# A change to a kernel

A Trainium2 kernel in raw Bass. Each change is traced through the code before it is run; then its result is given, and at the end why.

## The inputs

The reference program's inputs, by name, type and shape:

~~~text
L0_attn_x: float32 [4, 1024, 128]
L0_attn_Wq: float32 [128, 128]
L0_attn_bq: float32 [128]
L0_attn_Wk: float32 [128, 128]
L0_attn_bk: float32 [128]
L0_attn_Wv: float32 [128, 128]
L0_attn_bv: float32 [128]
L0_attn_Wo: float32 [128, 128]
L0_attn_bo: float32 [128]
L0_attn_beta: float32 [16]
L0_attn_t: float32 [16]
L0_attn_ln_w: float32 [128]
L0_attn_ln_b: float32 [128]
L0_ffn_gate_w: float32 [128, 8]
L0_ffn_gate_b: float32 [8]
L0_ffn_expert_w: float32 [8, 128, 128]
L0_ffn_expert_b: float32 [8, 128]
L1_attn_wq: float32 [128, 64]
L1_attn_bq: float32 [64]
L1_attn_wk: float32 [128, 64]
L1_attn_bk: float32 [64]
L1_attn_wv: float32 [128, 64]
L1_attn_bv: float32 [64]
L1_attn_wo: float32 [64, 128]
L1_attn_bo: float32 [128]
L1_ffn_Wq: float32 [128, 128]
L1_ffn_routers: float32 [255, 128]
L1_ffn_leaf_keys: float32 [256, 128]
L1_ffn_leaf_values: float32 [256, 128]
L1_ffn_Wout_w: float32 [128, 128]
L1_ffn_Wout_b: float32 [128]
~~~

## The kernel

This version passes the check below. Parts that the changes do not touch are left out, as marked.

~~~python
from contextlib import ExitStack
import concourse.bass as bass
from concourse import mybir
F32 = mybir.dt.float32
BF16 = mybir.dt.bfloat16
I32 = mybir.dt.int32
ALU = mybir.AluOpType
ACT = mybir.ActivationFunctionType
AX = mybir.AxisListType
P = 128
B, N, D = 4, 1024, 128
TB = N // P
NT = B * TB
H, DH = 16, 8
NH = B * H
TILES = NH * TB
HALF = 512
EPS = 1e-5
SIGN_OFF = 0x7FFFFFFF
E = 8
THRESHOLD = 0.1
DA = 64
DEPTH = 8
LEAVES = 2 ** DEPTH
NODES = LEAVES - 1
MASKED = -100000000000.0
PARTS = 3
TERMS = PARTS * PARTS * DH
MROW = 96
SIGMA_ROWS = 96
SLOTS = 3
LOG_LAG, EXP_LAG = 5, 6
PV_LAG = 9
TAU_LAG = 13
CHUNK = 2
SIG_RING = 12
TAU_RING = 6
GROWN_RING = 3
WHOLE, OF = TB + 2, 2 * TB
COLS = DH + 1
PAIRS = [(kind, half) for kind in range(2) for half in range(2)]
SUMS_AT = PV_LAG + TB
TURN_AT = SUMS_AT + 2
BATCH_SLOTS = H * TB
SLOTS_ALL = TILES + 22
PREPARE_AT = 24
LATER = 22
def uses():
    def project(b):
        return [("project", b, name) for name in ("h0", "h1", "q0", "k0", "q1", "k1", "v0", "v1")]
# ... lines 51 to 66 left out
def pooled(tiles):
    return tiles - (tiles + OF - 1 - WHOLE) // OF
USE, MISC = uses(), misc_turns()
ALL = 1e9
class Beside:
    def __init__(self, pieces):
        self.pieces, self.due = pieces, -1.0
# ... lines 74 to 76 left out
def known(value):
    return isinstance(value, int)
def wait(eng, signal, value):
    if not known(value) or value > 0:
        eng.wait_ge(signal, value)
def alone(eng, passed):
    eng.sem_inc(passed, 1)
# ... lines 84 to 90 left out
def build(nc, a, out):
    with ExitStack() as ctx:
        def sb(name, shape, dt=F32):
            return ctx.enter_context(nc.sbuf_tensor(name, shape, dt))
        w = {}
        w["ident"] = sb("ident", [P, P])
# ... lines 97 to 115 left out
        for engine in ("dve", "pool", "act", "pe"):
            w[f"{engine}_passed"] = ctx.enter_context(nc.semaphore(f"{engine}_passed"))
# ... lines 118 to 121 left out
def attend_heads(nc, a, w):
    with ExitStack() as ctx:
        def sb(name, shape, dt=F32):
            return ctx.enter_context(nc.sbuf_tensor(name, shape, dt))
        def ps(name, shape, dt=F32):
            return ctx.enter_context(nc.psum_tensor(name, shape, dt))
        def sem(name):
            return ctx.enter_context(nc.semaphore(name))
        def dram(name, shape, dt):
            return nc.dram_tensor(name, shape, dt, kind="Internal").ap()
        ident, x, f, wt, eps = w["ident"], w["x"], w["f"], w["wt"], w["eps"]
# ... lines 133 to 180 left out
        def xt(b, t):
            return x[:, b * TB + t, :]
        def xs(b, g):
            return x[:, b * TB + 4 * g:b * TB + 4 * g + 4, :]
        def bank(n):
            return ps_side[n % 2]
# ... lines 187 to 189 left out
            def load(dst, src, signal):
                sp.dma_start(dst, src).then_inc(signal, 16)
# ... lines 192 to 194 left out
            def column(name):
                return a[name].rearrange("(p o) -> p o", o=1)
            def rows_of(name):
                return a[name].partition_broadcast(P)
# ... lines 199 to 262 left out
        def _(pe):
            def take(n):
                wait(pe, side_read[n % 2], n // 2)
            def read(n):
                pe.wait_ge(side_read[n % 2], n // 2 + 1)
            def done(mm, n):
                mm.then_inc(side_ready[n % 2], 1)
            def turn_four(n, tile_of):
                take(n)
# ... lines 272 to 274 left out
            def project(b, t0):
                z0 = b
                def u(name):
                    return USE["project", b, name]
                for g in range(2):
                    yield t0 + 6 + g
                    pe.wait_ge(z_ready, 2 * z0 + g + 1)
                    turn_four(u(f"h{g}"), lambda t: h[:, 4 * g + t, :])
                for i, (g, s) in enumerate((g, s) for g in range(2) for s in range(2)):
                    n = u(f"{'qk'[s]}{g}")
                    yield t0 + 8 + i
                    if b == 0 and i == 0:
                        pe.wait_ge(wt_ready, 1)
                    read(u(f"h{g}"))
                    take(n)
                    done(pe.matmul(bank(n)[:, :], wt[:, s, :], zt[:, g * HALF:(g + 1) * HALF], start=True, stop=True), n)
                for g in range(2):
                    n = u(f"v{g}")
                    yield t0 + 18.5 + g
                    take(n)
                    for t in range(4):
                        at = (4 * g + t) * P
                        mm = pe.matmul(bank(n)[:, t * P:(t + 1) * P], zt[:, at:at + P], wt[:, 2, :], start=True, stop=True)
                    done(mm, n)
# ... lines 299 to 327 left out
            def sigma_scores(g, half):
                slot, keys = g // TB % SLOTS, slice(g % TB * P, (g % TB + 1) * P)
                wait(pe, run_ready, 2 * g - 1 + half)
                pe.matmul(ps_sig[:, half, :], kop[0:SIGMA_ROWS, slot, keys],
                          qop[0:SIGMA_ROWS, slot, half * HALF:(half + 1) * HALF], start=True, stop=True).then_inc(sig_ready, 1)
            def tau_scores(g):
                head, of = g // TB, g % TB
                if of == 0:
                    pe.wait_ge(mrow_loaded, 32 * head + 32)
                wait(pe, tau_done, g)
                for half in range(2):
                    mm = pe.matmul(ps_tau[:, half, :], kop[:, head % SLOTS, of * P:(of + 1) * P],
                                   qop[:, head % SLOTS, half * HALF:(half + 1) * HALF], start=True, stop=True)
                mm.then_inc(tau_ready, 1)
            def turn_running(head, half):
                pe.wait_ge(run_ready, 2 * TB * (head + 1) - 1 + half)
                wait(pe, misc_done, MISC[f"run{half}", head])
                for t in range(4):
                    q = half * HALF + t * P
                    mm = pe.transpose(ps_misc[:, t * P:(t + 1) * P], run[:, head % 2, q:q + P], ident[:, :])
                mm.then_inc(misc_ready, 1)
            def turn_maxima(head):
                pe.wait_ge(misc_done, MISC["max", head])
                pe.transpose(ps_misc[0:TB, 0:P], rowmax[:, :], ident[:, :]).then_inc(misc_ready, 1)
            def turn_sums(of):
                pe.wait_ge(sums_ready, of + 1)
                wait(pe, misc_done, MISC["sums", of])
                for t in range(4):
                    mm = pe.transpose(ps_misc[:, t * P:(t + 1) * P], sums[:, t * P:(t + 1) * P], ident[:, :])
                mm.then_inc(misc_ready, 1)
            def weigh(i):
                of, j = i // TB, i % TB
                if i == 0:
                    pe.wait_ge(acc_set, 1)
                if j == 0:
                    wait(pe, sums_ready, of)
                    if of % H == 0 and of < NH:
                        for g in range(2):
                            read(USE["project", of // H, f"v{g}"])
                kinds = []
                if of >= 1:
                    pe.wait_ge(tau_done, i - TB + 1)
                    kinds.append(0)
                if of < NH:
                    pe.wait_ge(sig_done, i // CHUNK + 1)
                    kinds.append(1)
                for q, (kind, half) in enumerate(PAIRS):
                    if kind in kinds:
                        weights = tau[:, (i - TB) % TAU_RING] if kind == 0 else sig[:, i % SIG_RING]
                        mm = pe.matmul(ps_acc[32 * q:32 * q + COLS, :], v[:, (of - 1 + kind) % (2 * H), j, :],
                                       weights[:, half * HALF:(half + 1) * HALF], start=j == 0, stop=j == TB - 1)
                mm.then_inc(pv_done, 1)
            beside = Beside(side())
            pe.wait_ge(ident_step, 2)
            pe.wait_ge(w_loaded, 16 * 3)
            for i in range(3):
                mm = pe.transpose(ps_tau[:, 0, i * P:(i + 1) * P], raw[:, i, :], ident[:, :])
            mm.then_inc(wt_turned, 1)
            for _ in project(0, 0):
                pass
# ... lines 388 to 415 left out
        def _(dve):
            def arrived(n):
                dve.wait_ge(side_ready[n % 2], n // 2 + 1)
            def read(n):
                dve.wait_ge(side_read[n % 2], n // 2 + 1)
            def done(ins, n):
                ins.then_inc(side_read[n % 2], 1)
            def stat(b, t):
                dve.bn_stats(stats[:, t, :], xt(b, t)).then_inc(stats_ready, 1)
            def aggregate(z0):
                dve.wait_ge(stats_ready, TB * (z0 + 1))
# ... lines 427 to 429 left out
            def take_shift(z0):
                dve.wait_ge(rstd_ready, z0 + 1)
                dve.scalar_tensor_tensor(out=shift[:, :], in0=mv[:, :, 0], scalar=-1.0, in1=rstd[:, :],
                                         op0=ALU.mult, op1=ALU.mult).then_inc(shift_ready, 1)
            def project(b, t0):
                z0 = b
                for g in range(2):
                    for t in range(4 * g, 4 * g + 4):
                        yield t0 + 0.25 * t
                        if t == 0:
                            dve.wait_ge(x_loaded[b], 32)
                        stat(b, t)
                yield t0 + 2.2
                aggregate(z0)
                yield t0 + 4
                take_shift(z0)
                for i, (g, s) in enumerate((g, s) for g in range(2) for s in range(2)):
                    n = USE["project", b, f"{'qk'[s]}{g}"]
                    yield t0 + (10, 11, 15.5, 16.2)[i]
                    dve.wait_ge(hi_ready, 4 * b + i + 1)
                    wait(dve, low_ready, 4 * b + i - 1)
                    done(dve.scalar_tensor_tensor(out=rest[:, s, :], in0=bank(n)[:, :], scalar=(bq, bk)[s][:, 0:1],
                                                  in1=parts[:, s, 0, :], op0=ALU.add, op1=ALU.subtract), n)
                for g in range(2):
                    n = USE["project", b, f"v{g}"]
                    yield t0 + 19.5 + g
                    arrived(n)
                    if b >= 2:
                        dve.wait_ge(pv_done, TB * (H * (b - 1) + 1))
                    done(dve.tensor_tensor(v[:, b % 2 * H:(b % 2 + 1) * H, 4 * g:4 * g + 4, 0:DH].rearrange("p h t d -> p t h d"),
                                           bank(n)[:, :].rearrange("p (t h d) -> p t h d", t=4, h=H),
                                           bv[:, :].rearrange("p (h d) -> p h d", h=H).unsqueeze(1)
                                           .to_broadcast([P, 4, H, DH]), ALU.add), n)
# ... lines 463 to 466 left out
            def magnitude(g, half):
                dve.wait_ge(sig_ready, 2 * g + half + 1)
                if half == 0:
                    wait(dve, pv_done, g - SIG_RING + 1)
                cols = slice(half * HALF, (half + 1) * HALF)
                dve.tensor_scalar(sig[:, g % SIG_RING, cols].bitcast(I32), ps_sig[:, half, :].bitcast(I32),
                                  SIGN_OFF, None, ALU.bitwise_and).then_inc(mag_ready, 1)
            def maximum(g, half):
                cols, of = slice(half * HALF, (half + 1) * HALF), g // TB % 2
# ... lines 476 to 484 left out
            def maxima_rows(head):
                dve.wait_ge(misc_ready, MISC["max", head] + 1)
                wait(dve, mrow_loaded, 32 * head)
                dve.tensor_scalar(mrow[:, 0, :], ps_misc[0:TB, 0:P], -1.0, None, ALU.mult).then_inc(mrow_ready, 1)
                dve.wait_ge(mrow_ready, head + 1)
                dve.scalar_tensor_tensor(out=mrow[:, 1, :], in0=ps_misc[0:TB, 0:P], scalar=-1.0, in1=mrow[:, 0, :],
                                         op0=ALU.mult, op1=ALU.subtract).then_inc(misc_done, 1)
            def take_sums(of):
                dve.wait_ge(pv_done, TB * of + TB)
# ... lines 494 to 500 left out
            def invert(of):
                dve.wait_ge(misc_ready, MISC["sums", of] + 1)
                wait(dve, norm_step, normed(of))
                dve.reciprocal(rden[:, :, :], turned[:, :, :, DH]).then_inc(norm_step, 1)
            def divide(of):
# ... lines 506 to 508 left out
                if of >= 1:
                    dve.tensor_tensor(turned[:, :, 0:2, 0:DH], turned[:, :, 0:2, 0:DH], over(0), ALU.mult).then_inc(norm_step, 1)
                else:
                    ins.then_inc(misc_done, 1)
            def complete(of):
                dve.wait_ge(norm_step, normed(of) + 2)
                dve.tensor_tensor(result(of - 1), turned[:, :, 0:2, 0:DH], result(of - 1), ALU.add).then_inc(misc_done, 1)
            beside = Beside(side())
            dve.memset(qop[64:P, :, :], 0.0).then_inc(pads_set, 1)
# ... lines 518 to 528 left out
            dve.wait_ge(b_loaded, 16 * 6)
            dve.tensor_scalar(shape[:, :, 0], beta_t[:, 0, :], float(DH) ** 0.5, None, ALU.mult).then_inc(shape_step, 1)
            dve.wait_ge(shape_step, 1)
            dve.tensor_tensor(beta_t[:, 1, :], shape[:, :, 0], beta_t[:, 1, :], ALU.mult).then_inc(shape_step, 1)
            dve.wait_ge(shape_step, 2)
            dve.tensor_tensor(shape[:, :, 1], beta_t[:, 1, :], beta_t[:, 1, :], ALU.mult).then_inc(shape_step, 1)
            for g in range(SLOTS_ALL):
                head, of = g // TB - 1, (g - TURN_AT) // TB
# ... lines 537 to 565 left out
        def _(act):
# ... lines 567 to 586 left out
            def project(b, t0):
                z0 = b
                def u(name):
                    return USE["project", b, name]
                yield t0 + 3
                take_rstd(z0)
                for g in range(2):
                    yield t0 + 5 + g
                    normal(z0, b, g)
                for g in range(2):
                    yield t0 + 7 + g
                    copy_turned(u(f"h{g}"), g)
                pairs = [(g, s) for g in range(2) for s in range(2)]
                def high(i):
                    g, s = pairs[i]
                    n = u(f"{'qk'[s]}{g}")
                    arrived(n)
                    wait(act, stored, 16 * 2 * PARTS * (2 * b + g))
                    act.activation(parts[:, s, 0, :], bank(n)[:, :], ACT.Identity, bias=(bq, bk)[s][:, 0:1]).then_inc(hi_ready, 1)
                def middle(i):
                    g, s = pairs[i]
                    read(u(f"{'qk'[s]}{g}"))
                    act.activation(parts[:, s, 1, :], rest[:, s, :], ACT.Copy).then_inc(mid_ready, 1)
                for i, at in ((0, 9), (1, 10)):
                    yield t0 + at
                    high(i)
                for i, at in ((0, 11), (1, 12)):
                    yield t0 + at
                    middle(i)
                for i, at in ((2, 14.7), (3, 15.5)):
                    yield t0 + at
                    high(i)
                for i, at in ((2, 16.5), (3, 17)):
                    yield t0 + at
                    middle(i)
# ... lines 622 to 656 left out
            def tau_weights(g):
                act.wait_ge(tau_ready, g + 1)
                wait(act, pv_done, g - TAU_RING + TB + 1 if g >= TAU_RING else 0)
                act.activation(tau[:, g % TAU_RING, :], ps_tau[:, :, :].rearrange("p h q -> p (h q)"),
                               ACT.Exp, scale=float(DH) ** -0.5).then_inc(tau_done, 1)
# ... lines 662 to 689 left out
        def _(pool):
            def project(b, t0):
                z0 = b
                for g in range(2):
                    hs = h[:, 4 * g:4 * g + 4, :]
                    yield t0 + 7 + 1.5 * g
                    pool.wait_ge(z_ready, 2 * z0 + g + 1)
                    pool.tensor_tensor(xs(b, g), xs(b, g), hs, ALU.add).then_inc(x_step, 1)
                for i, (g, s) in enumerate((g, s) for g in range(2) for s in range(2)):
                    yield t0 + (11.5, 12.2, 17, 17.6)[i]
                    pool.wait_ge(mid_ready, 4 * b + i + 1)
                    pool.tensor_tensor(parts[:, s, 2, :], rest[:, s, :], parts[:, s, 1, :], ALU.subtract).then_inc(low_ready, 1)
                for g in range(2):
                    yield t0 + 19 + g
                    pool.wait_ge(x_step, 4 * b + 2 + g)
                    pool.tensor_tensor(xs(b, g), xs(b, g), ln_b[:, :].unsqueeze(1).to_broadcast([P, 4, D]), ALU.add)\
                        .then_inc(x_step, 1)
            def side():
                for b in range(B - 1):
                    yield from project(b + 1, b * BATCH_SLOTS)
            def grow(g):
                pool.wait_ge(mag_ready, 2 * g + 2)
                wait(pool, sq_ready, pooled(max(0, g - GROWN_RING + 1)))
                alone(pool, pool_passed)
                pool.tensor_scalar(grown[:, g % GROWN_RING, :], sig[:, g % SIG_RING, :], 1.0, shape[:, g // TB % H, 0:1],
                                   ALU.mult, ALU.add).then_inc(grown_ready, 1)
            beside = Beside(side())
            pool.memset(ident[:, :], 0.0).then_inc(ident_step, 1)
            pool.wait_ge(ident_step, 1)
            pool.affine_select(out=ident[:, :], in_=ident[:, :], compare_op=ALU.not_equal, fill=1.0,
                               base=0, pattern=[[-1, P]], channel_multiplier=1).then_inc(ident_step, 1)
            pool.memset(eps[:, :], EPS).then_inc(pool_set, 1)
            pool.memset(v[:, :, :, DH:COLS], 2.0).then_inc(pool_set, 1)
            pool.memset(w["causal"][:, :], 0.0).then_inc(pool_set, 1)
            pool.wait_ge(pool_set, 3)
            pool.affine_select(out=w["causal"][:, :], in_=w["causal"][:, :], compare_op=ALU.is_ge,
                               fill=MASKED * float(DA) ** 0.5, base=0, pattern=[[-1, P]], channel_multiplier=1)\
                .then_inc(pool_set, 1)
            for _ in project(0, 0):
                pass
            pool.wait_ge(shape_step, 3)
            grow(0)
            for g in range(TILES):
                if g + 1 < TILES and (g + 1) % OF != WHOLE:
                    grow(g + 1)
                beside.upto(g)
                if g % OF == WHOLE:
                    continue
                pool.wait_ge(grown_ready, pooled(g + 1))
                t = grown[:, g % GROWN_RING, :]
                pool.tensor_tensor(sig[:, g % SIG_RING, :], t, t, ALU.mult).then_inc(sq_ready, 1)
                beside.upto(g + 0.5)
def take_stats(dve, tile_of, stats, mv, stats_ready, mv_ready, before, passed):
# ... lines 743 to 753 left out
def take_shift(dve, mv, rstd, shift, rstd_ready, shift_ready, turn):
    dve.wait_ge(rstd_ready, turn + 1)
    dve.scalar_tensor_tensor(out=shift[:, :], in0=mv[:, :, 0], scalar=-1.0, in1=rstd[:, :],
                             op0=ALU.mult, op1=ALU.mult).then_inc(shift_ready, 1)
def normal_tiles(act, w, out, tile_of, rstd, shift, shift_ready, done, turn):
    act.wait_ge(shift_ready, turn + 1)
# ... lines 760 to 763 left out
def four(rows):
    return rows[:, :].unsqueeze(1).to_broadcast([P, 4, rows.shape[-1]])
def mix_experts(nc, w):
    with ExitStack() as ctx:
        def sb(name, shape, dt=F32):
            return ctx.enter_context(nc.sbuf_tensor(name, shape, dt))
        def sem(name):
            return ctx.enter_context(nc.semaphore(name))
# ... lines 772 to 783 left out
        inv = sb("gate_inverse", [P, 2, TB])
# ... lines 785 to 788 left out
        ps_t = ctx.enter_context(nc.psum_tensor("ps_mt", [P, 2, HALF], F32))
        ps_y = ctx.enter_context(nc.psum_tensor("ps_my", [P, 2, HALF], F32))
        ps_e = ctx.enter_context(nc.psum_tensor("ps_me", [P, 2, 2, HALF], F32))
        turned, turned_read = sem("m_turned"), sem("m_turned_read")
# ... lines 793 to 799 left out
        GATE = 11
        block = ctx.enter_context(nc.Block())
        def xt(b, t):
            return w["x"][:, bass.ds(b * TB + t, 1), :].rearrange("p o d -> p (o d)")
        @block.scalar
        def _(act):
            def take_weights(b):
                wait(act, bias_ready, b * TB)
                for g in range(2):
                    act.wait_ge(turned, b * 3 * TB + (2 * TB + 4 * (g + 1)))
                    act.activation(weight_t[:, g * HALF:(g + 1) * HALF], ps_t[0:E, g, :], ACT.Copy)\
                       .then_inc(turned_read, 1)
            def take_turned(b, use, read, before):
                for g in range(2):
                    act.wait_ge(turned, b * 3 * TB + (use * TB + 4 * (g + 1)))
                    wait(act, read, before)
                    act.activation(turned_sb[:, use, g * HALF:(g + 1) * HALF], ps_t[:, g, :], ACT.Copy)\
                       .then_inc(turned_read, 1)
            def normal_and_gate(b):
                take_turned(b, 0, y_ready, b * TB)
                take_rstd(act, w, mv[:, 0], lnv[:, 0], rstd[:, 0], mv_ready[0], ln_ready[0], rstd_ready[0], b)
                take_rstd(act, w, mv[:, 1], lnv[:, 1], rstd[:, 1], mv_ready[1], ln_ready[1], rstd_ready[1], b)
                take_turned(b, 1, e_ready, b * 2 * TB)
                act.wait_ge(gate_step, b * GATE + 3)
                act.activation(prob[:, :, :], lg[:, :, :], ACT.Exp).then_inc(exp_ready, 1)
            act.preload_act_table_set("natural_log_exp_and_others")
            rounds(act, [(0, take_weights), (1, normal_and_gate)])
        @block.tensor
        def _(pe):
            def ft(b, t):
                return w["f"][:, bass.ds(b, 1), t, :, :].rearrange("p o h d -> p (o h d)")
            def project(b):
                wait(pe, turned_read, b * 6)
                for t in range(TB):
                    pe.transpose(ps_t[:, t // 4, (t % 4) * P:(t % 4 + 1) * P], ft(b, t), w["ident"][:, :]).then_inc(turned, 1)
                wait(pe, bias_added, b * 2)
                for t in range(TB):
                    if t % 4 == 0:
                        pe.wait_ge(turned_read, b * 6 + (1 + t // 4))
                    pe.matmul(ps_y[:, t // 4, (t % 4) * P:(t % 4 + 1) * P], turned_sb[:, 0, t * P:(t + 1) * P],
                              w["wt"][:, 3, :], start=True, stop=True).then_inc(y_ready, 1)
            def gate(b):
                for t in range(TB):
                    pe.wait_ge(z_ready, b * TB + (t + 1))
                    pe.transpose(ps_t[:, t // 4, (t % 4) * P:(t % 4 + 1) * P], z[:, t, :], w["ident"][:, :])\
                      .then_inc(turned, 1)
                pe.wait_ge(y_biased, b * 2 + 2)
                for t in range(TB):
                    if t % 4 == 0:
                        pe.wait_ge(turned_read, b * 6 + (3 + t // 4))
                    pe.matmul(ps_y[:, 0, t * E:(t + 1) * E], turned_sb[:, 1, t * P:(t + 1) * P], w["gate"][:, :],
                              start=True, stop=True).then_inc(gate_ready, 1)
            def experts(pair):
                def part(b):
                    for half in range(2):
                        wait(pe, e_step, b * TB * E + max(0, 2 * E * (pair - 1) + E * (half + 1)))
                        for t in (2 * pair, 2 * pair + 1):
                            pe.matmul(ps_e[:, t % 2, half, :], turned_sb[:, 1, t * P:(t + 1) * P],
                                      w["experts"][:, 4 * half:4 * half + 4, :], start=True, stop=True).then_inc(e_ready, 1)
                return part
            def biases(b):
                pe.wait_ge(gate_step, b * GATE + GATE)
                for t in range(TB):
                    pe.transpose(ps_t[0:E, t // 4, (t % 4) * P:(t % 4 + 1) * P], weight[:, t, :], w["ident"][:, :])\
                      .then_inc(turned, 1)
                for t in range(TB):
                    if t % 4 == 0:
                        pe.wait_ge(turned_read, b * 6 + (5 + t // 4))
                    pe.matmul(ps_y[:, t // 4, (t % 4) * P:(t % 4 + 1) * P], weight_t[:, t * P:(t + 1) * P],
                              w["expert_b"][:, :], start=True, stop=True).then_inc(bias_ready, 1)
            rounds(pe, [(0, experts(0)), (0, biases), (0, experts(1)), (1, project), (0, experts(2)),
                        (0, experts(3)), (1, gate)])
        @block.gpsimd
        def _(pool):
            def each(rows):
                return rows[:, :].unsqueeze(1).to_broadcast([P, TB, D])
            for b in range(B):
                xs = w["x"][:, bass.ds(b * TB, TB), :]
                pool.wait_ge(yn_ready, b * TB + TB)
                pool.wait_ge(x_ready, b)
                alone(pool, w["pool_passed"])
                pool.tensor_tensor(yn[:, :, :], yn[:, :, :], each(w["ln_w"]), ALU.mult).then_inc(x_step, 1)
                pool.wait_ge(x_step, b + 1)
                alone(pool, w["pool_passed"])
                pool.tensor_tensor(xs, xs, yn[:, :, :], ALU.add).then_inc(x_ready, 1)
        @block.vector
        def _(dve):
            def project(b):
                wait(dve, yn_ready, b * TB)
                for g in range(2):
                    dve.wait_ge(y_ready, b * TB + 4 * (g + 1))
                    dve.tensor_tensor(y[:, 4 * g:4 * g + 4, :], ps_y[:, g, :].rearrange("p (t d) -> p t d", t=4),
                                      four(w["bo"]), ALU.add).then_inc(y_biased, 1)
                dve.wait_ge(y_biased, b * 2 + 2)
                take_stats(dve, lambda t: y[:, t, :], stats[:, 0], mv[:, 0], stats_ready[0], mv_ready[0], b * TB,
                           w["dve_passed"])
                dve.wait_ge(mv_ready[0], b * TB + TB)
                dve.wait_ge(rstd_ready[0], b + 1)
                wait(dve, x_ready, b)
                for t in range(TB):
                    dve.tensor_scalar(yn[:, t, :], y[:, t, :], mv[:, 0, t, 0:1], rstd[:, 0, t:t + 1],
                                      ALU.subtract, ALU.mult).then_inc(yn_ready, 1)
            def normalise(b):
                dve.wait_ge(x_ready, b + 1)
# ... lines 904 to 908 left out
                for t in range(TB):
                    dve.tensor_scalar(z[:, t, :], xt(b, t), mv[:, 1, t, 0:1], rstd[:, 1, t:t + 1],
                                      ALU.subtract, ALU.mult).then_inc(z_ready, 1)
            def gate(b):
                step = [0]
# ... lines 914 to 934 left out
                then(dve.tensor_tensor(weight[:, :, :], kept[:, :, :], each(inv[:, 1, :]), ALU.mult))
                assert step[0] == GATE
            def experts(pair):
                def part(b):
                    done = 2 * E * pair
                    if pair == 1:
                        dve.wait_ge(bias_added, b * 2 + 2)
                    for e in range(E):
                        for t in (2 * pair, 2 * pair + 1):
                            if e > 0:
                                dve.wait_ge(e_step, b * TB * E + (done - 1))
                            if e % 4 == 0:
                                dve.wait_ge(e_ready, b * 2 * TB + (4 * pair + 2 * (e // 4) + t % 2 + 1))
                            dve.scalar_tensor_tensor(out=xt(b, t), in0=ps_e[:, t % 2, e // 4, (e % 4) * D:(e % 4 + 1) * D],
                                                     scalar=weight[:, t, e:e + 1], in1=xt(b, t),
                                                     op0=ALU.mult, op1=ALU.add).then_inc(e_step, 1)
                            done += 1
                return part
            def biases(b):
                dve.wait_ge(e_step, b * TB * E + 2 * E)
                for g in range(2):
                    dve.wait_ge(bias_ready, b * TB + 4 * (g + 1))
                    xs = w["x"][:, bass.ds(b * TB + 4 * g, 4), :]
                    dve.tensor_tensor(xs, xs, ps_y[:, g, :].rearrange("p (t d) -> p t d", t=4), ALU.add)\
                       .then_inc(bias_added, 1)
            rounds(dve, [(0, experts(0)), (0, biases), (0, experts(1)), (1, project), (0, experts(2)),
                         (1, normalise), (0, experts(3)), (1, gate)])
def attend_causal(nc, w):
    with ExitStack() as ctx:
        def sb(name, shape, dt=F32):
            return ctx.enter_context(nc.sbuf_tensor(name, shape, dt))
        def ps(name, shape, dt=F32):
            return ctx.enter_context(nc.psum_tensor(name, shape, dt))
        def sem(name):
            return ctx.enter_context(nc.semaphore(name))
        stats, mv = sb("stats_c", [P, TB, 6]), sb("mv_c", [P, TB, 2])
        lnv, rstd = sb("lnv_c", [P, TB]), sb("rstd_c", [P, TB])
        z = sb("z_c", [P, TB, D])
        zt = sb("z_turned", [P, N])
        qk = sb("qk_c", [DA, 2, N])
        v = sb("v_c", [P, TB, DA])
        top, shift = sb("top_c", [P, TB]), sb("shift_c", [P, TB])
        prob = sb("prob_c", [P, 2, N])
        total, inv = sb("total_c", [P, TB]), sb("inverse_c", [P, TB])
        prob_t = sb("prob_t", [P, 2, N])
        mixed = sb("mixed", [P, 2, DA])
        mixed_t = sb("mixed_t", [DA, 2, P])
        ps_s = ps("ps_cs", [P, 2, 2, HALF])
        ps_t = ps("ps_ct", [P, 2, HALF])
        ps_o = ps("ps_co", [P, HALF])
        ps_x = ps("ps_cx", [P, HALF])
        stats_ready, mv_ready, ln_ready, rstd_ready = sem("c_stats"), sem("c_mv"), sem("c_ln"), sem("c_rstd")
        z_ready, turned, zt_ready = sem("c_z"), sem("c_turned"), sem("c_zt")
        proj_ready, qk_ready, v_ready, v_done = sem("c_proj"), sem("c_qk"), sem("c_v"), sem("c_v_done")
        s_ready, masked, max_step = sem("c_scores"), sem("c_masked"), sem("c_max")
        exp_ready, p_turned, p_copied = sem("c_exp"), sem("c_p_turned"), sem("c_p_copied")
        o_ready, inv_ready, mixed_ready = sem("c_out"), sem("c_inverse"), sem("c_mixed")
        m_turned, m_copied, add_ready, x_done = sem("c_m_turned"), sem("c_m_copied"), sem("c_add"), sem("c_x_done")
        x_biased = sem("c_x_biased")
        EARLY = 6
        block = ctx.enter_context(nc.Block())
        def xt(b, t):
            return w["x"][:, bass.ds(b * TB + t, 1), :].rearrange("p o d -> p (o d)")
        @block.vector
        def _(dve):
            def normalise(b):
                take_stats(dve, lambda t: xt(b, t), stats, mv, stats_ready, mv_ready, b * TB, w["dve_passed"])
                dve.wait_ge(mv_ready, b * TB + TB)
                dve.wait_ge(rstd_ready, b + 1)
                wait(dve, turned, b * TB)
                for t in range(TB):
                    dve.tensor_scalar(z[:, t, :], xt(b, t), mv[:, t, 0:1], rstd[:, t:t + 1],
                                      ALU.subtract, ALU.mult).then_inc(z_ready, 1)
            def weigh(b, i):
                dve.wait_ge(exp_ready, b * TB + (i + 1))
                dve.reciprocal(inv[:, i:i + 1], total[:, i:i + 1]).then_inc(inv_ready, 1)
                dve.wait_ge(inv_ready, b * TB + (i + 1))
                dve.wait_ge(o_ready, b * TB + (i + 1))
                dve.tensor_scalar(mixed[:, i % 2, :], ps_o[:, 0:DA], inv[:, i:i + 1], None, ALU.mult)\
                   .then_inc(mixed_ready, 1)
            def add(b, i):
                dve.wait_ge(x_biased, b * 2 + (1 if i < 4 else 2))
                dve.wait_ge(add_ready, b * TB + (i + 1))
                dve.tensor_tensor(xt(b, i), xt(b, i), ps_x[:, 0:D], ALU.add).then_inc(x_done, 1)
            def turned_half(b, i, g):
                n = min(4, i + 1 - 4 * g)
                dve.wait_ge(p_turned, b * 12 + (sum(1 + (k >= 4) for k in range(i)) + (g + 1)))
                dve.tensor_copy(prob_t[:, i % 2, g * HALF:g * HALF + n * P], ps_t[:, g, 0:n * P]).then_inc(p_copied, 1)
            def steps(b, tiles):
                for i in tiles:
                    dve.wait_ge(s_ready, b * TB + (i + 1))
                    diagonal = ps_s[:, i % 2, i // 4, (i % 4) * P:(i % 4 + 1) * P]
                    dve.tensor_tensor(diagonal, diagonal, w["causal"][:, :], ALU.add).then_inc(masked, 1)
                    dve.wait_ge(masked, b * TB + (i + 1))
                    dve.tensor_reduce(top[:, i:i + 1],
                                      ps_s[:, i % 2, :, :].rearrange("p f k -> p (f k)")[:, 0:(i + 1) * P],
                                      AX.X, ALU.max).then_inc(max_step, 1)
                    dve.wait_ge(max_step, b * 2 * TB + (2 * i + 1))
                    dve.tensor_scalar(shift[:, i:i + 1], top[:, i:i + 1], -float(DA) ** -0.5, None, ALU.mult)\
                       .then_inc(max_step, 1)
                    if i >= 1:
                        for g in range(1 + (i - 1) // 4):
                            turned_half(b, i - 1, g)
                    if i >= 2:
                        weigh(b, i - 2)
                    if i >= 3:
                        add(b, i - 3)
            def begin(b):
                dve.wait_ge(v_ready, b * TB + TB)
                dve.tensor_tensor(v[:, :, :], ps_x[:, :].rearrange("p (t d) -> p t d", t=TB),
                                  w["bv1"][:, :].unsqueeze(1).to_broadcast([P, TB, DA]), ALU.add).then_inc(v_done, 1)
                steps(b, range(EARLY))
            def end(b):
                steps(b, range(EARLY, TB))
                for g in range(2):
                    turned_half(b, TB - 1, g)
                for i in (TB - 2, TB - 1):
                    weigh(b, i)
                    add(b, i - 1)
                add(b, TB - 1)
                dve.wait_ge(x_done, b * TB + TB)
            rounds(dve, [(0, begin), (1, normalise), (0, end)])
        @block.scalar
        def _(act):
            def mixed_half(b, i):
                act.wait_ge(m_turned, b * TB + (i + 1))
                act.activation(mixed_t[:, i % 2, :], ps_x[0:DA, P:2 * P], ACT.Copy).then_inc(m_copied, 1)
            def steps(b, tiles):
                for i in tiles:
                    act.wait_ge(max_step, b * 2 * TB + (2 * i + 2))
                    act.activation(prob[:, i % 2, 0:(i + 1) * P],
                                   ps_s[:, i % 2, :, :].rearrange("p f k -> p (f k)")[:, 0:(i + 1) * P], ACT.Exp,
                                   bias=shift[:, i:i + 1], scale=float(DA) ** -0.5, accum_out=total[:, i:i + 1])\
                       .then_inc(exp_ready, 1)
                    if i >= 2:
                        mixed_half(b, i - 2)
            def take_qk(b, g):
                for s in range(2):
                    act.wait_ge(proj_ready, b * 4 + (2 * g + s + 1))
                    act.activation(qk[:, s, g * HALF:(g + 1) * HALF], ps_s[0:DA, s, g, :], ACT.Identity,
                                   bias=w["b1"][:, s:s + 1]).then_inc(qk_ready, 1)
            def begin(b):
                for g in range(2):
                    act.wait_ge(turned, b * TB + 4 * (g + 1))
                    act.activation(zt[:, g * HALF:(g + 1) * HALF], ps_t[:, g, :], ACT.Copy).then_inc(zt_ready, 1)
                take_qk(b, 0)
                steps(b, range(1))
                take_qk(b, 1)
                steps(b, range(1, EARLY))
            def rstd_of(b):
                take_rstd(act, w, mv, lnv, rstd, mv_ready, ln_ready, rstd_ready, b)
            def end(b):
                steps(b, range(EARLY, TB))
                mixed_half(b, TB - 2)
                mixed_half(b, TB - 1)
            act.preload_act_table_set("natural_log_exp_and_others")
            rounds(act, [(0, begin), (1, rstd_of), (0, end)])
        @block.gpsimd
        def _(pool):
            for b in range(B):
                pool.wait_ge(z_ready, b * TB + TB)
                for g in range(2):
                    xs = w["x"][:, bass.ds(b * TB + 4 * g, 4), :]
                    pool.tensor_tensor(xs, xs, four(w["bo1"]), ALU.add).then_inc(x_biased, 1)
        @block.tensor
        def _(pe):
            for b in range(B):
                for t in range(TB):
                    pe.wait_ge(z_ready, b * TB + (t + 1))
                    if t == 0:
                        pe.wait_ge(p_copied, b * 12)
                    pe.transpose(ps_t[:, t // 4, (t % 4) * P:(t % 4 + 1) * P], z[:, t, :], w["ident"][:, :])\
                      .then_inc(turned, 1)
                def project_qk(g):
                    pe.wait_ge(zt_ready, b * 2 + (g + 1))
                    for s in range(2):
                        pe.matmul(ps_s[0:DA, s, g, :], w["qkv1"][:, s, :], zt[:, g * HALF:(g + 1) * HALF],
                                  start=True, stop=True).then_inc(proj_ready, 1)
                pe.wait_ge(exp_ready, b * TB)
                project_qk(0)
                pe.wait_ge(zt_ready, b * 2 + 2)
                pe.wait_ge(x_done, b * TB)
                for t in range(TB):
                    pe.matmul(ps_x[:, t * DA:(t + 1) * DA], zt[:, t * P:(t + 1) * P], w["qkv1"][:, 2, :],
                              start=True, stop=True).then_inc(v_ready, 1)
                def scores(i):
                    if i == 0:
                        pe.wait_ge(qk_ready, b * 4 + 2)
                    else:
                        if i == 4:
                            pe.wait_ge(qk_ready, b * 4 + 4)
                        pe.wait_ge(exp_ready, b * TB + (i - 1))
                    for g in range(1 + i // 4):
                        n = min(4, i + 1 - 4 * g) * P
                        mm = pe.matmul(ps_s[:, i % 2, g, 0:n], qk[:, 0, i * P:(i + 1) * P],
                                       qk[:, 1, g * HALF:g * HALF + n], start=True, stop=True)
                    mm.then_inc(s_ready, 1)
                def turn_weights(i):
                    pe.wait_ge(exp_ready, b * TB + (i + 1))
                    for g in range(1 + i // 4):
                        pe.wait_ge(p_copied, b * 12 + sum(1 + (k >= 4) for k in range(i)))
                        for k in range(4 * g, min(4 * g + 4, i + 1)):
                            mm = pe.transpose(ps_t[:, g, (k % 4) * P:(k % 4 + 1) * P], prob[:, i % 2, k * P:(k + 1) * P],
                                              w["ident"][:, :])
                        mm.then_inc(p_turned, 1)
                def weigh(i):
                    pe.wait_ge(p_copied, b * 12 + sum(1 + (k >= 4) for k in range(i + 1)))
                    if i == 0:
                        pe.wait_ge(v_done, b + 1)
                    pe.wait_ge(mixed_ready, b * TB + i)
                    for k in range(i + 1):
                        mm = pe.matmul(ps_o[:, 0:DA], prob_t[:, i % 2, k * P:(k + 1) * P], v[:, k, :],
                                       start=(k == 0), stop=(k == i))
                    mm.then_inc(o_ready, 1)
                def turn_mixed(i):
                    pe.wait_ge(mixed_ready, b * TB + (i + 1))
                    pe.wait_ge(x_done, b * TB + i)
                    alone(pe, w["pe_passed"])
                    pe.transpose(ps_x[0:DA, P:2 * P], mixed[:, i % 2, :], w["ident"][:, :]).then_inc(m_turned, 1)
                def project(i):
                    pe.wait_ge(m_copied, b * TB + (i + 1))
                    pe.matmul(ps_x[:, 0:D], mixed_t[:, i % 2, :], w["wo1"][:, :], start=True, stop=True)\
                      .then_inc(add_ready, 1)
                scores(0)
                project_qk(1)
                for i in range(TB):
                    if i + 1 < TB:
                        scores(i + 1)
                    turn_weights(i)
                    if i >= 2:
                        turn_mixed(i - 2)
                    if i >= 1:
                        weigh(i - 1)
                    if i >= 2:
                        project(i - 2)
                turn_mixed(TB - 2)
                weigh(TB - 1)
                project(TB - 2)
                turn_mixed(TB - 1)
                project(TB - 1)
def descend_tree(nc, w, out):
    with ExitStack() as ctx:
        def sb(name, shape, dt=F32):
            return ctx.enter_context(nc.sbuf_tensor(name, shape, dt))
        def ps(name, shape, dt=F32):
            return ctx.enter_context(nc.psum_tensor(name, shape, dt))
        def sem(name):
            return ctx.enter_context(nc.semaphore(name))
        stats, mv = sb("stats_d", [P, TB, 6]), sb("mv_d", [P, TB, 2])
        lnv, rstd = sb("lnv_d", [P, TB]), sb("rstd_d", [P, TB])
        z = sb("z_d", [P, TB, D])
        zt = sb("zt_d", [P, N])
        right = sb("right", [P, B, TB, LEAVES])
        reach = [sb(f"reach{i}", [P, TB, LEAVES]) for i in range(2)]
        reach_t = sb("reach_t", [P, TB, 2, P])
        ps_t = ps("ps_dt", [P, 2, HALF])
        ps_g = ps("ps_dg", [P, 2, HALF])
        ps_l = ps("ps_dl", [P, 2, HALF])
        ps_x = ps("ps_dx", [P, 2, HALF])
        stats_ready, mv_ready, ln_ready, rstd_ready = sem("d_stats"), sem("d_mv"), sem("d_ln"), sem("d_rstd")
        z_ready, turned, zt_ready = sem("d_z"), sem("d_turned"), sem("d_zt")
        logit_ready, right_ready, level = sem("d_logit"), sem("d_right"), sem("d_level")
        leaf_turned, leaf_copied = sem("d_leaf_turned"), sem("d_leaf_copied")
        add_ready, x_biased, x_done, stored = sem("d_add"), sem("d_x_biased"), sem("d_x_done"), sem("d_stored")
        block = ctx.enter_context(nc.Block())
        def xt(b, t):
            return w["x"][:, bass.ds(b * TB + t, 1), :].rearrange("p o d -> p (o d)")
        LEVELS = 2 * DEPTH
        @block.vector
        def _(dve):
            def normalise(b):
                take_stats(dve, lambda t: xt(b, t), stats, mv, stats_ready, mv_ready, b * TB, w["dve_passed"])
                dve.wait_ge(mv_ready, b * TB + TB)
                dve.wait_ge(rstd_ready, b + 1)
                wait(dve, turned, b * TB)
                for t in range(TB):
                    dve.tensor_scalar(z[:, t, :], xt(b, t), mv[:, t, 0:1], rstd[:, t:t + 1],
                                      ALU.subtract, ALU.mult).then_inc(z_ready, 1)
            def descend(b):
                dve.wait_ge(right_ready, b * 4 + 4)
                wait(dve, leaf_turned, b * 4)
                for d in range(DEPTH):
                    n = 2 ** d
                    new = reach[d % 2][:, :, 0:2 * n].rearrange("p t (n s) -> p t n s", s=2)
                    g = right[:, bass.ds(b, 1), :, n - 1:2 * n - 1].rearrange("p o t n -> p (o t) n")
                    if d == 0:
                        dve.tensor_copy(new[:, :, :, 1], g).then_inc(level, 1)
                        dve.tensor_scalar(new[:, :, :, 0], g, -1.0, 1.0, ALU.mult, ALU.add).then_inc(level, 1)
                    else:
                        old = reach[(d - 1) % 2][:, :, 0:n]
                        dve.wait_ge(level, b * LEVELS + 2 * d)
                        dve.tensor_tensor(new[:, :, :, 1], old, g, ALU.mult).then_inc(level, 1)
                        dve.wait_ge(level, b * LEVELS + (2 * d + 1))
                        dve.tensor_tensor(new[:, :, :, 0], old, new[:, :, :, 1], ALU.subtract).then_inc(level, 1)
            def add(b):
                for g in range(2):
                    dve.wait_ge(x_biased, b * 2 + (g + 1))
                    dve.wait_ge(add_ready, b * TB + 4 * (g + 1))
                    xs = w["x"][:, bass.ds(b * TB + 4 * g, 4), :]
                    dve.tensor_tensor(xs, xs, ps_x[:, g, :].rearrange("p (t d) -> p t d", t=4), ALU.add)\
                       .then_inc(x_done, 1)
            rounds(dve, [(1, normalise), (0, descend), (-1, add)])
        @block.scalar
        def _(act):
            def branch(b):
                take_rstd(act, w, mv, lnv, rstd, mv_ready, ln_ready, rstd_ready, b)
                for g in range(2):
                    act.wait_ge(turned, b * TB + 4 * (g + 1))
                    act.activation(zt[:, g * HALF:(g + 1) * HALF], ps_t[:, g, :], ACT.Copy).then_inc(zt_ready, 1)
                for g in range(4):
                    act.wait_ge(logit_ready, b * TB + 2 * (g + 1))
                    alone(act, w["act_passed"])
                    act.activation(right[:, bass.ds(b, 1), 2 * g:2 * g + 2, 0:NODES].rearrange("p o t n -> p (o t) n"),
                                   ps_g[:, g % 2, :].rearrange("p (t n) -> p t n", t=2)[:, :, 0:NODES], ACT.Sigmoid)\
                       .then_inc(right_ready, 1)
            def take_leaves(b):
                for g in range(4):
                    act.wait_ge(leaf_turned, b * 4 + (g + 1))
                    act.activation(reach_t[:, 2 * g:2 * g + 2, :, :].rearrange("p t i d -> p (t i d)"),
                                   ps_l[:, g % 2, :], ACT.Copy).then_inc(leaf_copied, 1)
            rounds(act, [(1, branch), (0, take_leaves)])
        @block.gpsimd
        def _(pool):
            for b in range(B):
                pool.wait_ge(z_ready, b * TB + TB)
                for g in range(2):
                    xs = w["x"][:, bass.ds(b * TB + 4 * g, 4), :]
                    pool.tensor_tensor(xs, xs, four(w["bout"]), ALU.add).then_inc(x_biased, 1)
        @block.tensor
        def _(pe):
            def logits(b):
                wait(pe, zt_ready, b * 2)
                for t in range(TB):
                    pe.wait_ge(z_ready, b * TB + (t + 1))
                    pe.transpose(ps_t[:, t // 4, (t % 4) * P:(t % 4 + 1) * P], z[:, t, :], w["ident"][:, :])\
                      .then_inc(turned, 1)
                for t in range(TB):
                    if t % 4 == 0:
                        pe.wait_ge(zt_ready, b * 2 + (1 + t // 4))
                    if t % 2 == 0:
                        wait(pe, right_ready, b * 4 + max(t // 2 - 1, 0))
                    at = (t % 2) * LEAVES
                    pe.matmul(ps_g[:, t // 2 % 2, at:at + NODES], zt[:, t * P:(t + 1) * P], w["router"][:, :],
                              start=True, stop=True).then_inc(logit_ready, 1)
            def leaves(b):
                pe.wait_ge(level, b * LEVELS + LEVELS)
                last = reach[(DEPTH - 1) % 2]
                for g in range(4):
                    wait(pe, leaf_copied, b * 4 + max(g - 1, 0))
                    for t in range(2 * g, 2 * g + 2):
                        for i in range(2):
                            at = (t % 2) * LEAVES + i * P
                            mm = pe.transpose(ps_l[:, g % 2, at:at + P], last[:, t, i * P:(i + 1) * P], w["ident"][:, :])
                    mm.then_inc(leaf_turned, 1)
                wait(pe, x_done, b * 2)
                for t in range(TB):
                    pe.wait_ge(leaf_copied, b * 4 + (t // 2 + 1))
                    for i in range(2):
                        mm = pe.matmul(ps_x[:, t // 4, (t % 4) * P:(t % 4 + 1) * P], reach_t[:, t, i, :],
                                       w["leaf"][:, i, :], start=(i == 0), stop=(i == 1))
                    mm.then_inc(add_ready, 1)
            rounds(pe, [(1, logits), (0, leaves)])
        @block.sync
        def _(sp):
            for b in range(B):
                sp.wait_ge(x_done, b * 2 + 2)
                sp.dma_start(out[bass.ds(b, 1)].rearrange("o (t p) d -> p (o t) d", p=P),
                             w["x"][:, bass.ds(b * TB, TB), :]).then_inc(stored, 16)
            sp.wait_ge(stored, 16 * B)
_INS = ["L0_attn_x"] + [f"L0_attn_{n}" for n in ("Wq", "bq", "Wk", "bk", "Wv", "bv", "Wo", "bo", "beta", "t", "ln_w", "ln_b")]\
# ... lines 1305 to 1307 left out
def kernel(**inputs):
# ... lines 1309 to 1313 left out
    for name in _INS:
        x = np.ascontiguousarray(inputs[name])
        arrays[f"in_{name}"] = x
        drams[name] = nc.dram_tensor(f"in_{name}", x.shape, mybir.dt.from_np(x.dtype), kind="ExternalInput").ap()
    out = nc.dram_tensor("out", (B, N, D), F32, kind="ExternalOutput").ap()
# ... lines 1319 to 1322 left out
~~~

## The check

Each version is built for the chip and then run in the instruction-level simulator with its race detector on. The run must end, and the outputs must be finite and agree with the reference within bounds. A version can fail by a data race, a semaphore race, a deadlock, NaN or inf, wrong values, a read of memory that it has not written, or a refusal by the build. The simulator fills memory that was never written with NaN and refuses most reads of bytes that still belong to an earlier tile.

## Change 1, to the kernel above

~~~diff
--- before.py
+++ after.py
@@ -977,7 +977,6 @@
         prob = sb("prob_c", [P, 2, N])
         total, inv = sb("total_c", [P, TB]), sb("inverse_c", [P, TB])
         prob_t = sb("prob_t", [P, 2, N])
-        mixed = sb("mixed", [P, 2, DA])
         mixed_t = sb("mixed_t", [DA, 2, P])
         ps_s = ps("ps_cs", [P, 2, 2, HALF])
         ps_t = ps("ps_ct", [P, 2, HALF])
@@ -988,8 +987,8 @@
         proj_ready, qk_ready, v_ready, v_done = sem("c_proj"), sem("c_qk"), sem("c_v"), sem("c_v_done")
         s_ready, masked, max_step = sem("c_scores"), sem("c_masked"), sem("c_max")
         exp_ready, p_turned, p_copied = sem("c_exp"), sem("c_p_turned"), sem("c_p_copied")
-        o_ready, inv_ready, mixed_ready = sem("c_out"), sem("c_inverse"), sem("c_mixed")
-        m_turned, m_copied, add_ready, x_done = sem("c_m_turned"), sem("c_m_copied"), sem("c_add"), sem("c_x_done")
+        o_ready, inv_ready = sem("c_out"), sem("c_inverse")
+        m_copied, add_ready, x_done = sem("c_m_copied"), sem("c_add"), sem("c_x_done")
         x_biased = sem("c_x_biased")
         EARLY = 6
         block = ctx.enter_context(nc.Block())
@@ -1008,14 +1007,12 @@
             def weigh(b, i):
                 dve.wait_ge(exp_ready, b * TB + (i + 1))
                 dve.reciprocal(inv[:, i:i + 1], total[:, i:i + 1]).then_inc(inv_ready, 1)
-                dve.wait_ge(inv_ready, b * TB + (i + 1))
-                dve.wait_ge(o_ready, b * TB + (i + 1))
-                dve.tensor_scalar(mixed[:, i % 2, :], ps_o[:, 0:DA], inv[:, i:i + 1], None, ALU.mult)\
-                   .then_inc(mixed_ready, 1)
             def add(b, i):
                 dve.wait_ge(x_biased, b * 2 + (1 if i < 4 else 2))
                 dve.wait_ge(add_ready, b * TB + (i + 1))
-                dve.tensor_tensor(xt(b, i), xt(b, i), ps_x[:, 0:D], ALU.add).then_inc(x_done, 1)
+                dve.wait_ge(inv_ready, b * TB + (i + 1))
+                dve.scalar_tensor_tensor(out=xt(b, i), in0=ps_x[:, 0:D], scalar=inv[:, i:i + 1], in1=xt(b, i),
+                                         op0=ALU.mult, op1=ALU.add).then_inc(x_done, 1)
             def turned_half(b, i, g):
                 n = min(4, i + 1 - 4 * g)
                 dve.wait_ge(p_turned, b * 12 + (sum(1 + (k >= 4) for k in range(i)) + (g + 1)))
@@ -1057,8 +1054,9 @@
         @block.scalar
         def _(act):
             def mixed_half(b, i):
-                act.wait_ge(m_turned, b * TB + (i + 1))
-                act.activation(mixed_t[:, i % 2, :], ps_x[0:DA, P:2 * P], ACT.Copy).then_inc(m_copied, 1)
+                act.wait_ge(o_ready, b * TB + (i + 1))
+                wait(act, add_ready, b * TB + (i - 1))
+                act.activation(mixed_t[:, i % 2, :], ps_o[0:DA, 0:P], ACT.Copy).then_inc(m_copied, 1)
             def steps(b, tiles):
                 for i in tiles:
                     act.wait_ge(max_step, b * 2 * TB + (2 * i + 2))
@@ -1141,18 +1139,14 @@
                     pe.wait_ge(p_copied, b * 12 + sum(1 + (k >= 4) for k in range(i + 1)))
                     if i == 0:
                         pe.wait_ge(v_done, b + 1)
-                    pe.wait_ge(mixed_ready, b * TB + i)
+                    wait(pe, m_copied, b * TB + i)
                     for k in range(i + 1):
-                        mm = pe.matmul(ps_o[:, 0:DA], prob_t[:, i % 2, k * P:(k + 1) * P], v[:, k, :],
+                        mm = pe.matmul(ps_o[0:DA, 0:P], v[:, k, :], prob_t[:, i % 2, k * P:(k + 1) * P],
                                        start=(k == 0), stop=(k == i))
                     mm.then_inc(o_ready, 1)
-                def turn_mixed(i):
-                    pe.wait_ge(mixed_ready, b * TB + (i + 1))
-                    pe.wait_ge(x_done, b * TB + i)
-                    alone(pe, w["pe_passed"])
-                    pe.transpose(ps_x[0:DA, P:2 * P], mixed[:, i % 2, :], w["ident"][:, :]).then_inc(m_turned, 1)
                 def project(i):
                     pe.wait_ge(m_copied, b * TB + (i + 1))
+                    wait(pe, x_done, b * TB + i)
                     pe.matmul(ps_x[:, 0:D], mixed_t[:, i % 2, :], w["wo1"][:, :], start=True, stop=True)\
                       .then_inc(add_ready, 1)
                 scores(0)
@@ -1161,16 +1155,12 @@
                     if i + 1 < TB:
                         scores(i + 1)
                     turn_weights(i)
-                    if i >= 2:
-                        turn_mixed(i - 2)
                     if i >= 1:
                         weigh(i - 1)
                     if i >= 2:
                         project(i - 2)
-                turn_mixed(TB - 2)
                 weigh(TB - 1)
                 project(TB - 2)
-                turn_mixed(TB - 1)
                 project(TB - 1)
 def descend_tree(nc, w, out):
     with ExitStack() as ctx:
~~~

### Trace

1. Hunks in order.
- `mixed` (SBUF [128, 2, 64]) is dropped. `mixed_t`, `ps_o`, `ps_x` and `prob_t` keep their shapes.
- Semaphores `c_mixed` and `c_m_turned` go.
- DVE `weigh` keeps only the reciprocal into `inv`. The waits on `inv_ready` and `o_ready` and the scaled read of `ps_o` go.
- DVE `add` waits `inv_ready` and computes `ps_x * inv + x`.
- ACT `mixed_half` waits `o_ready` and `add_ready`, and copies `ps_o[0:DA, 0:P]` into `mixed_t[:, i % 2, :]`.
- PE `weigh` waits `m_copied` and swaps its operands, so the output is `ps_o[0:DA, 0:P]`.
- PE `turn_mixed` goes with its three calls. `project` gains a wait on `x_done`.

2. Does the algebra hold? A matmul gives `lhsT.T @ rhs`. `v[:, k, :]` is [128 keys, 64] and the `prob_t` block is [128 keys, 128 queries], so the output is [64, 128 queries], summed over k = 0..i. That is the unnormalised mix already turned. `project` then gives `mixed_t.T @ wo1` = [128 queries, 128]. The factor 1/total belongs to a query, which is now the partition, and `inv[:, i:i + 1]` is [128, 1]. Scaling after the linear projection gives the same result. The bias is added to x by Pool, outside the scaled term, so it is not scaled. Values match up to rounding.

3. Are the operands legal? All tiles are fp32. The output of 128 columns stays in one bank and starts at partition 0. ACT reads PSUM partitions 0..63 and writes SBUF partitions 0..63. `scalar_tensor_tensor` has one PSUM tensor, one SBUF tensor and an SBUF scalar, all starting at partition 0. The Trainium skill on PSUM allows at most one PSUM tensor input on VectorE, and `in0` is the only one. Output equals `in1` element for element. Legal.

4. `ps_o`: can PE overwrite it while ACT reads? `weigh(i)` has `wait(pe, m_copied, b * TB + i)`. For b=0: i=0 skips, i=1 needs 1, i=7 needs 7. For b=1, i=0 it needs 8, the last copy of batch 0. ACT reads after `o_ready >= b * TB + (i + 1)`, carried by the last matmul of the group. PE and ACT alternate on this bank, and DVE no longer touches it. The k=0 matmul has `start=True`, and no other group is open in that bank.

5. `mixed_t`: slot i % 2 was last read by `project(i-2)`, whose increment brings `add_ready` to b*8 + i - 1. The ACT wait is exactly that number. For b=0: i=0 gives -1 and i=1 gives 0, both skipped for an integer; i=2 gives 1; i=7 gives 6. For b=1: i=0 gives 7 (`project(6)`, slot 0), i=1 gives 8 (`project(7)`, slot 1). `rounds` is left out, so whether b there is a plain integer is not visible; with integers the guard in `wait` drops -1. The reader side is `m_copied >= b * TB + (i + 1)`.

6. `ps_x`: `project(i)` overwrites columns 0:128 that `add(i-1)` reads. The new wait `x_done >= b * TB + i` counts exactly the earlier adds: 0 for i=0, 7 for i=7, 8 for b=1, i=0. DVE also reads all of `ps_x` in `begin` to form v. Can `project(0)` run before that? PE waited `v_done >= b + 1` in `weigh(0)`, issued ahead of `project(0)`, so no. The v matmuls of the next batch wait `x_done >= b * TB`, after every add, and ACT no longer reads this bank.

7. `prob_t`: the removed DVE wait on `o_ready` had also kept `turned_half` from overwriting a slot still being read. Is anything left? At DVE step i, `turned_half(i-1)` writes slot (i-1) % 2, last read by PE `weigh(i-3)`. Its wait on `p_turned` needs `turn_weights(i-1)`, in PE iteration i-1, while `weigh(i-3)` is in iteration i-2. Case i=3: slot 0, reader `weigh(0)` in iteration 1, awaited transpose in iteration 2. Case i=7: slot 0, reader `weigh(4)` in iteration 5, transpose in iteration 6. The tail `turned_half(7)` waits on iteration 7, with `weigh(5)` in iteration 6. The Trainium skill on TensorE says matmuls start and complete in program order, and a transpose is a matmul. So `p_turned` covers those reads. For slots reused across batches, DVE has waited `x_done >= b * TB + TB`, which follows `project(7)` and therefore `weigh(7)`. This suspicion closes on `dve.wait_ge(p_turned, ...)`.

8. `prob`, `total`, `inv`, `v`. `exp(i)` rewrites the `prob` slot of i-2 after `max_step` of step i, and DVE had waited `p_turned` for i-2 in step i-1; that chain is unchanged. `reciprocal(i)` reads `total` after `exp_ready`, and ACT rewrites that column only in the next batch, behind `max_step` values that follow DVE's final `x_done` wait. Is `inv` stale in `add`, being a same-engine read after write? `dve.wait_ge(inv_ready, b * TB + (i + 1))` closes it. The next batch's reciprocal comes after that same `x_done` wait. `v` is rewritten after `v_ready`, from PE matmuls that follow all old `weigh` reads.

9. Can the new waits form a cycle? Take step n on each engine.
- DVE(n) needs `scores(n)`, `turn_weights(n-1)` and `project(n-3)`, all from PE(n-1), plus an earlier exp.
- ACT(n) needs `max_step` from DVE(n), `weigh(n-2)` from PE(n-1), and `project(n-4)` from PE(n-2).
- PE(n) needs exp n, `m_copied` up to n-1 (`mixed_half(n-2)`, in ACT(n)), the copies of n-1 in DVE(n), and `x_done` n-2 (`add(n-3)`, in DVE(n)).

No edge goes forward. At n=5 `project(3)` needs `m_copied` 4 and `x_done` 3, both issued in step 5, before `rstd_of` and `normalise` of the next batch.

Tail: `weigh(7)` needs `m_copied` 7, from `mixed_half(6)`, which needs `o_ready` 7 (PE iteration 7) and `add_ready` 5. `project(6)` needs `x_done` 6 from `add(5)`, served by `project(5)` in iteration 7. `mixed_half(7)` needs `o_ready` 8 and `add_ready` 6. `project(7)` needs `m_copied` 8 and `x_done` 7 from `add(6)`. All resolve.

10. Semaphore counts: `o_ready`, `m_copied`, `add_ready`, `inv_ready` and `x_done` each rise by 8 per batch from a single engine, so no wait can be met by a foreign increment. `attend_causal` is printed whole, and after the diff no use of `mixed`, `mixed_ready` or `m_turned` remains. Removing `alone(pe, ...)` removes no ordering, because no printed line waits on `pe_passed`.

11. Weighing: no fault was found. The riskiest new access is DVE's write of `prob_t` without the former `o_ready` wait, closed by the `p_turned` wait in `turned_half` with TensorE's in-order completion. Next is ACT's write of `mixed_t`, closed by `wait(act, add_ready, b * TB + (i - 1))`. The remaining doubt is the unseen `rounds`. The forecast is that the version passes.

Verdict before the run: it passes the check (chance of passing: 93 in 100).

### Result

The version passed the check. It also gave the right result on a Trainium2 chip.

## Why change 1 passed

A near version failed with a data race:

~~~text
PsumBankConflict: PSUM bank conflict (core 0): PE WRITE(ps_co) and the earlier Activation READ(ps_co) both use PSUM bank 6, partitions 0-31, and nothing orders them: the earlier instruction is Activation instruction #1206 and engine PE is only synchronized with Activation instructions through #1205.
Prior Instruction I-22740 : ACT Activation wait:S[c_out]>=1 out=[dt.float32@mixed_t_set:[[256, 64], [1, 128]]] in=[dt.float32@ps_co_set:[[512, 64], [1, 128]], 0, 1, 0] func=ActivationFunctionType.Copy  update:S[c_m_copied]++1
[cut]
~~~

From that version to this one:

~~~diff
--- before.py
+++ after.py
@@ -1057,5 +1057,5 @@
                 act.wait_ge(o_ready, b * TB + (i + 1))
                 wait(act, add_ready, b * TB + (i - 1))
-                act.activation(mixed_t[:, i % 2, :], ps_o[0:DA, i % 2 * P:(i % 2 + 1) * P], ACT.Copy).then_inc(m_copied, 1)
+                act.activation(mixed_t[:, i % 2, :], ps_o[0:DA, 0:P], ACT.Copy).then_inc(m_copied, 1)
             def steps(b, tiles):
                 for i in tiles:
@@ -1140,7 +1140,7 @@
                     if i == 0:
                         pe.wait_ge(v_done, b + 1)
-                    wait(pe, m_copied, b * TB + (i - 1))
+                    wait(pe, m_copied, b * TB + i)
                     for k in range(i + 1):
-                        mm = pe.matmul(ps_o[0:DA, i % 2 * P:(i % 2 + 1) * P], v[:, k, :], prob_t[:, i % 2, k * P:(k + 1) * P],
+                        mm = pe.matmul(ps_o[0:DA, 0:P], v[:, k, :], prob_t[:, i % 2, k * P:(k + 1) * P],
                                        start=(k == 0), stop=(k == i))
                     mm.then_inc(o_ready, 1)
~~~

`ps_o` is the easiest place to break. It is [128, 512] fp32, one bank, which ACT now reads in `mixed_half` and PE rewrites in `weigh`. `wait(pe, m_copied, b * TB + i)` makes PE wait for every earlier copy: `weigh(1)` needs 1, `weigh(7)` needs 7.

The near version alternated between two 128-column ranges of `ps_o` and waited `b * TB + (i - 1)`. For b=0, i=1 that is 0, so no wait for the copy of step 0 is made. The message names an Activation read with `wait:S[c_out]>=1`, which is `mixed_half(0)`, instruction #1206, while PE is ordered only through #1205. The shown part of the message gives no PE id, but the code leaves only `weigh(1)`: `weigh(0)` comes before that read, and `project(0)`, issued right after `weigh(1)`, waits for `m_copied` 1. Different columns do not help, because both fall in bank 6, partitions 0-31. The Trainium skill on PSUM states the rule: two engines must be kept apart by bank and quadrant, not by address, reads against writes included.

The other new reuses are ordered too. `wait(act, add_ready, b * TB + (i - 1))` guards the slots of `mixed_t`, `wait(pe, x_done, b * TB + i)` guards `ps_x`, and the `p_turned` wait with TensorE's in-order completion guards `prob_t`. Scaling by `inv` after the projection is sound, since each query's factor sits on its own partition.

The trace in hindsight. The forecast was right. Step 4 decided it: it takes the `ps_o` reuse and closes it with the `m_copied` wait, whose values 1, 7 and 8 recount correctly. Step 11 ranked `prob_t` as the riskiest access, while the near run shows `ps_o` to be a real hazard when the wait is one lower. The pass agrees with step 9 that the new waits resolve in the simulated run. Step 5 noted that `rounds` is left out. The pass shows that the order it gives works here, without showing its text. The right result on the chip was reported separately from the simulator pass.

To carry over. When a PSUM tile's reader moves to another engine, check that the writer's wait counts the reader's latest access to that bank and quadrant; separate columns of one bank do not make a double buffer.
